# A change to a kernel

A Trainium2 kernel in raw Bass. Each change is traced through the code before it is run; then its result is given, and at the end why.

## The inputs

From the reference program:

~~~python
kernel_name = 'mk_dlrm_tower_d1_rec_r8_c82fa5'
~~~

The reference program's inputs, by name, type and shape:

~~~text
dense_ctx: float32 [2048, 16]
ids: int32 [2048, 32]
tbl_0: float32 [1000, 64]
tbl_1: float32 [125000, 64]
tbl_2: float32 [1250, 64]
tbl_3: float32 [1250, 64]
tbl_4: float32 [1250, 64]
tbl_5: float32 [125000, 64]
tbl_6: float32 [1000, 64]
tbl_7: float32 [12500, 64]
tbl_8: float32 [1250, 64]
tbl_9: float32 [12500, 64]
tbl_10: float32 [1000, 64]
tbl_11: float32 [12500, 64]
tbl_12: float32 [1000, 64]
tbl_13: float32 [12500, 64]
tbl_14: float32 [1000, 64]
tbl_15: float32 [125000, 64]
tbl_16: float32 [12500, 64]
tbl_17: float32 [1000, 64]
tbl_18: float32 [12500, 64]
tbl_19: float32 [1250, 64]
tbl_20: float32 [1250, 64]
tbl_21: float32 [1250, 64]
tbl_22: float32 [1000, 64]
tbl_23: float32 [1000, 64]
tbl_24: float32 [1000, 64]
tbl_25: float32 [12500, 64]
tbl_26: float32 [12500, 64]
tbl_27: float32 [1000, 64]
tbl_28: float32 [1250, 64]
tbl_29: float32 [1000, 64]
tbl_30: float32 [1250, 64]
tbl_31: float32 [1000, 64]
W_top1: float32 [512, 512]
b_top1: float32 [512]
W_top2: float32 [512, 256]
b_top2: float32 [256]
W_top3: float32 [256, 1]
~~~

## The kernel

This version passes the check below.

~~~python
from contextlib import ExitStack
import concourse.bass as bass
from concourse import mybir
P = 128
BATCH = 2048
FIELDS = 32
EMBED = 64
DENSE = 16
PAIRS = FIELDS * (FIELDS - 1) // 2
H1 = 512
H2 = 256
TILES = BATCH // P
CHUNK = 512
CT = CHUNK // P
CHUNKS = BATCH // CHUNK
K1 = (PAIRS + DENSE) // P
K2 = H1 // P
K3 = H2 // P
HALF = FIELDS // 2
RING = HALF - 1
W1_AT = 0
W2_AT = W1_AT + K1 * H1
W3_AT = W2_AT + K2 * H2
B1_AT = W3_AT + K3
B2_AT = B1_AT + K2
ID_AT = B2_AT + K3
WEIGHT_COLS = ID_AT + P
def pair_order():
    return [(i, (i + d) % FIELDS) for d in range(1, HALF) for i in range(FIELDS)] + [
        (i, i + HALF) for i in range(HALF)]
def build_program(nc, ids, dense, weights, tables, out):
    f32 = mybir.dt.float32
    f32r = mybir.dt.float32r
    i32 = mybir.dt.int32
    ALU = mybir.AluOpType
    ACT = mybir.ActivationFunctionType
    AX = mybir.AxisListType
    with ExitStack() as stack:
        hold = stack.enter_context
        ids_sb = hold(nc.sbuf_tensor([P, TILES, FIELDS], i32))
        dense_sb = hold(nc.sbuf_tensor([P, TILES, DENSE], f32))
        w_sb = hold(nc.sbuf_tensor([P, WEIGHT_COLS], f32))
        w1_hi = hold(nc.sbuf_tensor([P, K1, H1], f32r))
        w1_lo = hold(nc.sbuf_tensor([P, K1, H1], f32r))
        rows = hold(nc.sbuf_tensor([P, 2, CT * FIELDS, EMBED], f32))
        sums = hold(nc.sbuf_tensor([P, 2, CT, FIELDS + HALF], f32))
        z = hold(nc.sbuf_tensor([P, 2, CT, PAIRS + DENSE], f32))
        zt_hi = hold(nc.sbuf_tensor([P, K1, CHUNK], f32r))
        zt_lo = hold(nc.sbuf_tensor([P, K1, CHUNK], f32r))
        h1 = hold(nc.sbuf_tensor([P, K2, CHUNK], f32))
        h2 = hold(nc.sbuf_tensor([P, K3, CHUNK], f32))
        y_sb = hold(nc.sbuf_tensor([1, P, TILES], f32))
        zt_ps = hold(nc.psum_tensor([P, 2, CHUNK], f32))
        h_ps = hold(nc.psum_tensor([P, 4, CHUNK], f32))
        y_ps = hold(nc.psum_tensor([P, CHUNK], f32))
        ids_loaded = hold(nc.semaphore())
        dense_loaded = hold(nc.semaphore())
        weights_loaded = hold(nc.semaphore())
        w1_hi_ready = hold(nc.semaphore())
        w1_lo_ready = hold(nc.semaphore())
        rows_gathered_0 = hold(nc.semaphore())
        rows_gathered_1 = hold(nc.semaphore())
        rows_summed = hold(nc.semaphore())
        sums_extended = hold(nc.semaphore())
        z_ready = hold(nc.semaphore())
        dense_placed = hold(nc.semaphore())
        z_transposed = hold(nc.semaphore())
        zt_hi_ready = hold(nc.semaphore())
        zt_lo_ready = hold(nc.semaphore())
        layer1_done = hold(nc.semaphore())
        h1_ready = hold(nc.semaphore())
        layer2_done = hold(nc.semaphore())
        h2_ready = hold(nc.semaphore())
        layer3_done = hold(nc.semaphore())
        y_ready = hold(nc.semaphore())
        y_stored = hold(nc.semaphore())
        block = hold(nc.Block())
        rows_gathered = [rows_gathered_0, rows_gathered_1]
        w1 = w_sb[:, W1_AT:W2_AT].rearrange("p (k m) -> p k m", k=K1)
        w2 = w_sb[:, W2_AT:W3_AT].rearrange("p (k m) -> p k m", k=K2)
        w3 = w_sb[:, W3_AT:B1_AT]
        b1 = w_sb[:, B1_AT:B2_AT]
        b2 = w_sb[:, B2_AT:ID_AT]
        identity = w_sb[:, ID_AT:ID_AT + P]
        @block.sync
        def _(sp):
            sp.dma_start(ids_sb[:], ids.rearrange("(p t) f -> p t f", p=P)).then_inc(ids_loaded, 16)
            sp.dma_start(dense_sb[:], dense.rearrange("(p t) f -> p t f", p=P)).then_inc(dense_loaded, 16)
            sp.dma_start(w_sb[:], weights).then_inc(weights_loaded, 16)
            sp.wait_ge(y_ready, CHUNKS)
            sp.dma_start(out.rearrange("b o -> o b"), y_sb[0:1].rearrange("o p t -> o (p t)")).then_inc(y_stored, 16)
            sp.wait_ge(y_stored, 16)
        @block.gpsimd
        def _(pool):
            pool.wait_ge(ids_loaded, 16)
            for c in range(CHUNKS):
                if c >= 2:
                    pool.wait_ge(rows_summed, c - 1)
                for t in range(CT):
                    for f in range(FIELDS):
                        pool.indirect_dma_start(
                            rows[:, c % 2, t * FIELDS + f, :], None, tables[f],
                            bass.IndirectOffsetOnAxis(ap=ids_sb[:, c * CT + t, f:f + 1], axis=0),
                        ).then_inc(rows_gathered[c % 2], 16)
        @block.vector
        def _(dve):
            dve.wait_ge(w1_hi_ready, 1)
            nc.vector.tensor_tensor(w1_lo[:], w1, w1_hi[:].bitcast(f32), op=ALU.subtract).then_inc(w1_lo_ready, 1)
            for c in range(CHUNKS):
                s = sums[:, c % 2]
                dve.wait_ge(rows_gathered[c % 2], 16 * CT * FIELDS * (c // 2 + 1))
                nc.vector.tensor_reduce(s[:, :, 0:FIELDS], rows[:, c % 2].rearrange("p (t f) e -> p t f e", t=CT),
                                        axis=AX.X, op=ALU.add).then_inc(rows_summed, 1)
                dve.wait_ge(rows_summed, c + 1)
                nc.vector.tensor_copy(s[:, :, FIELDS:FIELDS + HALF], s[:, :, 0:HALF]).then_inc(sums_extended, 1)
                dve.wait_ge(sums_extended, c + 1)
                if c >= 2:
                    dve.wait_ge(z_transposed, K1 * (c - 1))
                for t in range(CT):
                    first = s[:, t, None, 0:FIELDS].to_broadcast([P, RING, FIELDS])
                    v = s[:, t, 1:1 + RING]
                    second = bass.AP(tensor=v.tensor, offset=v.offset, ap=[list(v.ap[0]), [1, RING], [1, FIELDS]])
                    nc.vector.tensor_tensor(z[:, c % 2, t, 0:RING * FIELDS].rearrange("p (d i) -> p d i", d=RING),
                                            first, second, op=ALU.mult)
                nc.vector.tensor_tensor(z[:, c % 2, :, RING * FIELDS:PAIRS], s[:, :, 0:HALF], s[:, :, HALF:FIELDS],
                                        op=ALU.mult).then_inc(z_ready, 1)
                for k in range(K1):
                    n = c * K1 + k
                    dve.wait_ge(zt_hi_ready, n + 1)
                    nc.vector.tensor_tensor(zt_lo[:, k], zt_ps[:, n % 2], zt_hi[:, k].bitcast(f32),
                                            op=ALU.subtract).then_inc(zt_lo_ready, 1)
        @block.scalar
        def _(act):
            act.wait_ge(weights_loaded, 16)
            nc.scalar.copy(w1_hi[:], w1).then_inc(w1_hi_ready, 1)
            act.wait_ge(dense_loaded, 16)
            for c in range(CHUNKS):
                if c >= 2:
                    act.wait_ge(z_transposed, K1 * (c - 1))
                nc.scalar.copy(z[:, c % 2, :, PAIRS:], dense_sb[:, c * CT:(c + 1) * CT, :]).then_inc(dense_placed, 1)
                for k in range(K1):
                    n = c * K1 + k
                    if k == 0 and c:
                        act.wait_ge(layer1_done, K2 * c)
                    act.wait_ge(z_transposed, n + 1)
                    nc.scalar.copy(zt_hi[:, k], zt_ps[:, n % 2]).then_inc(zt_hi_ready, 1)
                for m in range(K2):
                    n = c * K2 + m
                    if m == 0 and c:
                        act.wait_ge(layer2_done, K3 * c)
                    act.wait_ge(layer1_done, n + 1)
                    nc.scalar.activation(h1[:, m], h_ps[:, n % 2], ACT.Relu, bias=b1[:, m:m + 1]).then_inc(h1_ready, 1)
                for m in range(K3):
                    n = c * K3 + m
                    if m == 0 and c:
                        act.wait_ge(layer3_done, c)
                    act.wait_ge(layer2_done, n + 1)
                    nc.scalar.activation(h2[:, m], h_ps[:, 2 + m], ACT.Relu, bias=b2[:, m:m + 1]).then_inc(h2_ready, 1)
                act.wait_ge(layer3_done, c + 1)
                nc.scalar.copy(y_sb[0:1, :, c * CT:(c + 1) * CT].rearrange("o p t -> o t p"),
                               y_ps[0:1, :].rearrange("o (t p) -> o t p", t=CT)).then_inc(y_ready, 1)
        @block.tensor
        def _(pe):
            pe.wait_ge(weights_loaded, 16)
            for c in range(CHUNKS):
                pe.wait_ge(z_ready, c + 1)
                pe.wait_ge(dense_placed, c + 1)
                for k in range(K1):
                    n = c * K1 + k
                    if n >= 2:
                        pe.wait_ge(zt_lo_ready, n - 1)
                    for t in range(CT):
                        last = nc.tensor.transpose(zt_ps[:, n % 2, t * P:(t + 1) * P],
                                                   z[:, c % 2, t, k * P:(k + 1) * P], identity)
                    last.then_inc(z_transposed, 1)
                if c == 0:
                    pe.wait_ge(w1_lo_ready, 1)
                for m in range(K2):
                    n = c * K2 + m
                    if n >= 2:
                        pe.wait_ge(h1_ready, n - 1)
                    for k in range(K1):
                        if m == 0:
                            pe.wait_ge(zt_lo_ready, c * K1 + k + 1)
                        w_hi, w_lo = (w[:, k, m * P:(m + 1) * P] for w in (w1_hi, w1_lo))
                        nc.tensor.matmul(h_ps[:, n % 2], w_hi, zt_hi[:, k], start=k == 0, stop=False)
                        nc.tensor.matmul(h_ps[:, n % 2], w_hi, zt_lo[:, k], start=False, stop=False)
                        last = nc.tensor.matmul(h_ps[:, n % 2], w_lo, zt_hi[:, k], start=False, stop=k == K1 - 1)
                    last.then_inc(layer1_done, 1)
                for m in range(K3):
                    if c:
                        pe.wait_ge(h2_ready, K3 * (c - 1) + m + 1)
                    for k in range(K2):
                        pe.wait_ge(h1_ready, c * K2 + k + 1)
                        last = nc.tensor.matmul(h_ps[:, 2 + m], w2[:, k, m * P:(m + 1) * P], h1[:, k],
                                                start=k == 0, stop=k == K2 - 1)
                    last.then_inc(layer2_done, 1)
                if c:
                    pe.wait_ge(y_ready, c)
                for k in range(K3):
                    pe.wait_ge(h2_ready, c * K3 + k + 1)
                    last = nc.tensor.matmul(y_ps[0:1, :], w3[:, k:k + 1], h2[:, k], start=k == 0, stop=k == K3 - 1)
                last.then_inc(layer3_done, 1)
def kernel(**inputs):
    import numpy as _np
    import concourse.bacc as _bacc
    from concourse import mybir as _mybir
    from concourse.bass_utils import run_bass_kernel_spmd as _run
    nc = _bacc.Bacc("TRN2", target_bir_lowering=False, num_devices=1)
    arrays = {}
    def put(name, a):
        arrays[name] = a = _np.ascontiguousarray(a)
        return nc.dram_tensor(name, a.shape, _mybir.dt.from_np(a.dtype), kind="ExternalInput").ap()
    row_of = {}
    for i in range(FIELDS - 1):
        for j in range(i + 1, FIELDS):
            row_of[i, j] = row_of[j, i] = len(row_of) // 2
    order = [row_of[p] for p in pair_order()] + list(range(PAIRS, PAIRS + DENSE))
    def by_partition(w):
        w = _np.asarray(w).reshape(-1, P, w.shape[-1] if w.ndim > 1 else 1)
        return w.transpose(1, 0, 2).reshape(P, -1)
    weights = _np.concatenate(
        [by_partition(_np.asarray(inputs["W_top1"])[order])]
        + [by_partition(inputs[n]) for n in ("W_top2", "W_top3", "b_top1", "b_top2")]
        + [_np.eye(P, dtype=_np.float32)], axis=1)
    args = [put("ids", inputs["ids"]), put("dense_ctx", inputs["dense_ctx"]), put("weights", weights),
            [put(f"tbl_{f}", inputs[f"tbl_{f}"]) for f in range(FIELDS)],
            nc.dram_tensor("out", (BATCH, 1), _mybir.dt.float32, kind="ExternalOutput").ap()]
    build_program(nc, *args)
    r = _run(nc, [arrays], core_ids=[0])
    return r.results[0]["out"]
~~~

## The check

Each version is built for the chip and then run in the instruction-level simulator with its race detector on. The run must end, and the outputs must be finite and agree with the reference within bounds. A version can fail by a data race, a semaphore race, a deadlock, NaN or inf, wrong values, a read of memory that it has not written, or a refusal by the build. The simulator fills memory that was never written with NaN and refuses most reads of bytes that still belong to an earlier tile.

## Change 1, to the kernel above

~~~diff
--- before.py
+++ after.py
@@ -10,27 +10,75 @@
 H1 = 512
 H2 = 256
 TILES = BATCH // P
-CHUNK = 512
-CT = CHUNK // P
-CHUNKS = BATCH // CHUNK
 K1 = (PAIRS + DENSE) // P
 K2 = H1 // P
 K3 = H2 // P
 HALF = FIELDS // 2
 RING = HALF - 1
-W1_AT = 0
-W2_AT = W1_AT + K1 * H1
+VOCAB = [1000, 125000, 1250, 1250, 1250, 125000, 1000, 12500, 1250, 12500, 1000, 12500, 1000, 12500, 1000, 125000,
+         12500, 1000, 12500, 1250, 1250, 1250, 1000, 1000, 1000, 12500, 12500, 1000, 1250, 1000, 1250, 1000]
+SLOTS = [f for v in (1000, 1250, 12500, 125000) for f in range(FIELDS) if VOCAB[f] == v]
+CHUNK_TILES = [4, 4, 4, 2, 2]
+CHUNK_SELECTED = [0, 5, 5, 5, 5]
+CHUNKS = len(CHUNK_TILES)
+FIRST_TILE = [sum(CHUNK_TILES[:c]) for c in range(CHUNKS)]
+CT = max(CHUNK_TILES)
+CHUNK = CT * P
+A_SLOTS = VOCAB.count(1000)
+B_SLOTS = VOCAB.count(1250)
+SMALL = A_SLOTS + B_SLOTS
+MIDDLE = VOCAB.count(12500)
+M_SEL = max(CHUNK_SELECTED)
+A_GROUPS = A_SLOTS // 2
+B_GROUPS = (B_SLOTS + 1) // 2
+S_GROUPS = A_GROUPS + B_GROUPS
+SEL_SLOTS = SMALL + M_SEL
+LA, LB, LM = 16, 20, 98
+A_COLS = A_GROUPS * LA
+B_COLS = B_GROUPS * LB
+S_COLS = A_COLS + B_COLS
+V_SMALL = 2 * S_COLS
+RS_COLS = S_COLS + M_SEL * LM
+SHIFT = 17
+MULTIPLIER = {LA: 16384, LB: 13108, LM: 2675}
+for _length, _rows in ((LA, 1000), (LB, 1250), (LM, 12500)):
+    assert (_rows >> 1) * MULTIPLIER[_length] < 1 << 24
+    assert all(((r >> 1) * MULTIPLIER[_length]) >> SHIFT == r // _length for r in range(_rows))
+PIECES = [("a", 0, j * A_COLS // 2, A_COLS // 2) for j in range(2)]
+PIECES += [("b", 0, j * B_COLS // 2, B_COLS // 2) for j in range(2)]
+PIECES += [("m", m, j * LM // 2, LM // 2) for m in range(M_SEL) for j in range(2)]
+PIECE_SLOTS = 3
+PIECE_COLS = max(n for _, _, _, n in PIECES)
+SMALL_PIECES = 4
+W2_AT = 0
 W3_AT = W2_AT + K2 * H2
 B1_AT = W3_AT + K3
 B2_AT = B1_AT + K2
 ID_AT = B2_AT + K3
 WEIGHT_COLS = ID_AT + P
+GROUPS = S_GROUPS + M_SEL
+BANKS = 3
+def _hi(c):
+    return [("hi", c, g) for g in range(S_GROUPS + CHUNK_SELECTED[c])]
+def _mlp(c):
+    return [("l1", c, m) for m in range(K2)] + [("l2", c, m) for m in range(K3)] + [("l3", c, 0)]
+BANK_ORDER = _hi(0) + _hi(1) + _hi(2) + _mlp(0) + _hi(3) + _mlp(1) + _hi(4) + _mlp(2) + _mlp(3) + _mlp(4)
+BANK_USE = {use: n for n, use in enumerate(BANK_ORDER)}
+def _small(c):
+    return [("small", c, t) for t in range(CHUNK_TILES[c])]
+def _middle(c):
+    return [("middle", c, t) for t in range(CHUNK_TILES[c] if CHUNK_SELECTED[c] else 0)]
+CANDIDATE_ORDER = (_small(0) + _small(1) + _small(2) + _middle(1) + _small(3) + _middle(2) + _small(4) + _middle(3)
+                   + _middle(4))
+CANDIDATE_USE = {use: n for n, use in enumerate(CANDIDATE_ORDER)}
+BETWEEN = [_small(2), _small(3) + _middle(2), _small(4) + _middle(3), _middle(4), []]
 def pair_order():
     return [(i, (i + d) % FIELDS) for d in range(1, HALF) for i in range(FIELDS)] + [
         (i, i + HALF) for i in range(HALF)]
-def build_program(nc, ids, dense, weights, tables, out):
+def build_program(nc, ids, ids_by_slot, dense, w1, weights, selectors, multipliers, rows_a, rows_b, rows_m, tables, out):
     f32 = mybir.dt.float32
     f32r = mybir.dt.float32r
+    bf16 = mybir.dt.bfloat16
     i32 = mybir.dt.int32
     ALU = mybir.AluOpType
     ACT = mybir.ActivationFunctionType
@@ -38,169 +86,468 @@
     with ExitStack() as stack:
         hold = stack.enter_context
         ids_sb = hold(nc.sbuf_tensor([P, TILES, FIELDS], i32))
+        hi_int = hold(nc.sbuf_tensor([P, TILES, SEL_SLOTS], i32))
+        lo = hold(nc.sbuf_tensor([P, TILES, SEL_SLOTS], f32))
+        hi_by_slot = hold(nc.sbuf_tensor([SEL_SLOTS, BATCH], bf16))
+        selector = hold(nc.sbuf_tensor([SEL_SLOTS, GROUPS, P], bf16))
+        multiplier = hold(nc.sbuf_tensor([SEL_SLOTS, 1], f32))
+        pieces = hold(nc.sbuf_tensor([P, PIECE_SLOTS, PIECE_COLS, EMBED], f32))
+        row_sums = hold(nc.sbuf_tensor([P, RS_COLS], f32))
+        rest = hold(nc.sbuf_tensor([P, RS_COLS], f32))
+        small_parts = hold(nc.sbuf_tensor([P, 3, V_SMALL], bf16))
+        middle_parts = hold(nc.sbuf_tensor([P, 3, M_SEL * LM], bf16))
+        small_hot = hold(nc.sbuf_tensor([P, 2, S_GROUPS, CHUNK], bf16))
+        middle_hot = hold(nc.sbuf_tensor([P, 2, M_SEL, CHUNK], bf16))
+        lo_hot = hold(nc.sbuf_tensor([P, CT, V_SMALL], bf16))
+        picked = hold(nc.sbuf_tensor([P, CT, V_SMALL], f32))
+        picked_middle = hold(nc.sbuf_tensor([P, 2, M_SEL, LM], bf16))
+        lane64 = hold(nc.sbuf_tensor([P, 1], f32))
+        lane128 = hold(nc.sbuf_tensor([P, 1], f32))
+        count_small = hold(nc.sbuf_tensor([P, V_SMALL], bf16))
+        count_middle = hold(nc.sbuf_tensor([P, LM], f32))
+        gathered_even = hold(nc.sbuf_tensor([P, CT * (FIELDS - SMALL), EMBED], f32))
+        gathered_odd = hold(nc.sbuf_tensor([P, CT * (FIELDS - SMALL - CHUNK_SELECTED[1]), EMBED], f32))
+        sums = hold(nc.sbuf_tensor([P, 2, CT, FIELDS + HALF], f32))
         dense_sb = hold(nc.sbuf_tensor([P, TILES, DENSE], f32))
         w_sb = hold(nc.sbuf_tensor([P, WEIGHT_COLS], f32))
         w1_hi = hold(nc.sbuf_tensor([P, K1, H1], f32r))
         w1_lo = hold(nc.sbuf_tensor([P, K1, H1], f32r))
-        rows = hold(nc.sbuf_tensor([P, 2, CT * FIELDS, EMBED], f32))
-        sums = hold(nc.sbuf_tensor([P, 2, CT, FIELDS + HALF], f32))
         z = hold(nc.sbuf_tensor([P, 2, CT, PAIRS + DENSE], f32))
         zt_hi = hold(nc.sbuf_tensor([P, K1, CHUNK], f32r))
         zt_lo = hold(nc.sbuf_tensor([P, K1, CHUNK], f32r))
         h1 = hold(nc.sbuf_tensor([P, K2, CHUNK], f32))
         h2 = hold(nc.sbuf_tensor([P, K3, CHUNK], f32))
-        y_sb = hold(nc.sbuf_tensor([1, P, TILES], f32))
+        y_sb = hold(nc.sbuf_tensor([1, 2, CHUNK], f32))
         zt_ps = hold(nc.psum_tensor([P, 2, CHUNK], f32))
-        h_ps = hold(nc.psum_tensor([P, 4, CHUNK], f32))
-        y_ps = hold(nc.psum_tensor([P, CHUNK], f32))
-        ids_loaded = hold(nc.semaphore())
-        dense_loaded = hold(nc.semaphore())
-        weights_loaded = hold(nc.semaphore())
-        w1_hi_ready = hold(nc.semaphore())
-        w1_lo_ready = hold(nc.semaphore())
-        rows_gathered_0 = hold(nc.semaphore())
-        rows_gathered_1 = hold(nc.semaphore())
-        rows_summed = hold(nc.semaphore())
-        sums_extended = hold(nc.semaphore())
-        z_ready = hold(nc.semaphore())
-        dense_placed = hold(nc.semaphore())
-        z_transposed = hold(nc.semaphore())
-        zt_hi_ready = hold(nc.semaphore())
-        zt_lo_ready = hold(nc.semaphore())
-        layer1_done = hold(nc.semaphore())
-        h1_ready = hold(nc.semaphore())
-        layer2_done = hold(nc.semaphore())
-        h2_ready = hold(nc.semaphore())
-        layer3_done = hold(nc.semaphore())
-        y_ready = hold(nc.semaphore())
-        y_stored = hold(nc.semaphore())
+        bank_ps = hold(nc.psum_tensor([P, BANKS, CHUNK], f32))
+        cand_ps = hold(nc.psum_tensor([P, 2, 512], f32))
+        ids_loaded = hold(nc.semaphore("ids_loaded"))
+        ids_by_slot_loaded = hold(nc.semaphore("ids_by_slot_loaded"))
+        multipliers_loaded = hold(nc.semaphore("multipliers_loaded"))
+        selectors_loaded = hold(nc.semaphore("selectors_loaded"))
+        dense_loaded = hold(nc.semaphore("dense_loaded"))
+        w1_loaded = hold(nc.semaphore("w1_loaded"))
+        weights_loaded = hold(nc.semaphore("weights_loaded"))
+        piece_loaded = [hold(nc.semaphore(f"piece_loaded_{s}")) for s in range(PIECE_SLOTS)]
+        piece_summed = hold(nc.semaphore("piece_summed"))
+        constants_ready = hold(nc.semaphore("constants_ready"))
+        parts_cleared = hold(nc.semaphore("parts_cleared"))
+        hi_steps = hold(nc.semaphore("hi_steps"))
+        lo_steps = hold(nc.semaphore("lo_steps"))
+        hi_ready = hold(nc.semaphore("hi_ready"))
+        selector_ready = hold(nc.semaphore("selector_ready"))
+        split_steps = hold(nc.semaphore("split_steps"))
+        parts_ready = hold(nc.semaphore("parts_ready"))
+        hot_ready = hold(nc.semaphore("hot_ready"))
+        lo_hot_ready = hold(nc.semaphore("lo_hot_ready"))
+        candidates_ready = hold(nc.semaphore("candidates_ready"))
+        candidates_read = hold(nc.semaphore("candidates_read"))
+        rows_gathered = [hold(nc.semaphore(f"rows_gathered_{c}")) for c in range(CHUNKS)]
+        small_summed = hold(nc.semaphore("small_summed"))
+        rows_summed = hold(nc.semaphore("rows_summed"))
+        sums_extended = hold(nc.semaphore("sums_extended"))
+        w1_hi_ready = hold(nc.semaphore("w1_hi_ready"))
+        w1_lo_ready = hold(nc.semaphore("w1_lo_ready"))
+        z_ready = hold(nc.semaphore("z_ready"))
+        dense_placed = hold(nc.semaphore("dense_placed"))
+        z_transposed = hold(nc.semaphore("z_transposed"))
+        zt_hi_ready = hold(nc.semaphore("zt_hi_ready"))
+        zt_lo_ready = hold(nc.semaphore("zt_lo_ready"))
+        bank_filled = hold(nc.semaphore("bank_filled"))
+        bank_read = hold(nc.semaphore("bank_read"))
+        y_stored = [hold(nc.semaphore(f"y_stored_{s}")) for s in range(2)]
         block = hold(nc.Block())
-        rows_gathered = [rows_gathered_0, rows_gathered_1]
-        w1 = w_sb[:, W1_AT:W2_AT].rearrange("p (k m) -> p k m", k=K1)
         w2 = w_sb[:, W2_AT:W3_AT].rearrange("p (k m) -> p k m", k=K2)
         w3 = w_sb[:, W3_AT:B1_AT]
         b1 = w_sb[:, B1_AT:B2_AT]
         b2 = w_sb[:, B2_AT:ID_AT]
         identity = w_sb[:, ID_AT:ID_AT + P]
+        slot_ids = z[0:SEL_SLOTS, 0].rearrange("p t k -> p (t k)").bitcast(i32)
+        selectors_in = z[0:SEL_SLOTS, 1].rearrange("p t k -> p (t k)")
+        def gathered(c):
+            n = FIELDS - SMALL - CHUNK_SELECTED[c]
+            buffer = (gathered_even, gathered_odd)[c % 2]
+            return buffer[:, 0:CHUNK_TILES[c] * n, :].rearrange("p (t f) e -> p t f e", t=CHUNK_TILES[c])
         @block.sync
         def _(sp):
+            def load_piece(n):
+                kind, m, first, cols = PIECES[n]
+                source = {"a": rows_a, "b": rows_b}[kind] if kind != "m" else rows_m[m]
+                if n >= PIECE_SLOTS:
+                    sp.wait_ge(piece_summed, n - PIECE_SLOTS + 1)
+                sp.dma_start(pieces[:, n % PIECE_SLOTS, 0:cols, :].rearrange("p c e -> p (c e)"),
+                             source[:, first * EMBED:(first + cols) * EMBED]).then_inc(piece_loaded[n % PIECE_SLOTS], 16)
             sp.dma_start(ids_sb[:], ids.rearrange("(p t) f -> p t f", p=P)).then_inc(ids_loaded, 16)
+            sp.dma_start(slot_ids[:, 0:BATCH], ids_by_slot).then_inc(ids_by_slot_loaded, 16)
+            load_piece(0)
+            load_piece(1)
+            load_piece(2)
+            sp.dma_start(w_sb[:], weights).then_inc(weights_loaded, 16)
+            sp.dma_start(h1[:].rearrange("p k m -> p (k m)"), w1).then_inc(w1_loaded, 16)
             sp.dma_start(dense_sb[:], dense.rearrange("(p t) f -> p t f", p=P)).then_inc(dense_loaded, 16)
-            sp.dma_start(w_sb[:], weights).then_inc(weights_loaded, 16)
-            sp.wait_ge(y_ready, CHUNKS)
-            sp.dma_start(out.rearrange("b o -> o b"), y_sb[0:1].rearrange("o p t -> o (p t)")).then_inc(y_stored, 16)
-            sp.wait_ge(y_stored, 16)
+            for n in range(3, len(PIECES)):
+                load_piece(n)
+            for c in range(CHUNKS):
+                n = CHUNK_TILES[c] * P
+                first = FIRST_TILE[c] * P
+                sp.wait_ge(bank_read, BANK_USE["l3", c, 0] + 1)
+                sp.dma_start(out[:, first:first + n], y_sb[0:1, c % 2, 0:n]).then_inc(y_stored[c % 2], 16)
+            sp.wait_ge(y_stored[0], 16 * ((CHUNKS + 1) // 2))
+            sp.wait_ge(y_stored[1], 16 * (CHUNKS // 2))
         @block.gpsimd
         def _(pool):
+            for h in range(2):
+                nc.gpsimd.iota(lane64[h * 64:h * 64 + 64, :], [[0, 1]], 0, 1,
+                               allow_small_or_imprecise_dtypes=True).then_inc(constants_ready, 1)
+            pool.wait_ge(constants_ready, 2)
+            nc.gpsimd.iota(lane128[:], [[0, 1]], 0, 1, allow_small_or_imprecise_dtypes=True).then_inc(constants_ready, 1)
+            nc.gpsimd.iota(count_small[:, 0:2 * A_COLS], [[0, 2 * A_GROUPS], [1, LA]], 0, 0,
+                           allow_small_or_imprecise_dtypes=True).then_inc(constants_ready, 1)
+            nc.gpsimd.iota(count_small[:, 2 * A_COLS:], [[0, 2 * B_GROUPS], [1, LB]], 0, 0,
+                           allow_small_or_imprecise_dtypes=True).then_inc(constants_ready, 1)
+            nc.gpsimd.iota(count_middle[:], [[1, LM]], 0, 0,
+                           allow_small_or_imprecise_dtypes=True).then_inc(constants_ready, 1)
             pool.wait_ge(ids_loaded, 16)
             for c in range(CHUNKS):
                 if c >= 2:
                     pool.wait_ge(rows_summed, c - 1)
-                for t in range(CT):
-                    for f in range(FIELDS):
+                for t in range(CHUNK_TILES[c]):
+                    for n, slot in enumerate(range(SMALL + CHUNK_SELECTED[c], FIELDS)):
                         pool.indirect_dma_start(
-                            rows[:, c % 2, t * FIELDS + f, :], None, tables[f],
-                            bass.IndirectOffsetOnAxis(ap=ids_sb[:, c * CT + t, f:f + 1], axis=0),
-                        ).then_inc(rows_gathered[c % 2], 16)
+                            gathered(c)[:, t, n, :], None, tables[slot],
+                            bass.IndirectOffsetOnAxis(ap=ids_sb[:, FIRST_TILE[c] + t, slot:slot + 1], axis=0),
+                        ).then_inc(rows_gathered[c], 16)
         @block.vector
         def _(dve):
-            dve.wait_ge(w1_hi_ready, 1)
-            nc.vector.tensor_tensor(w1_lo[:], w1, w1_hi[:].bitcast(f32), op=ALU.subtract).then_inc(w1_lo_ready, 1)
-            for c in range(CHUNKS):
+            def sum_piece(n):
+                kind, m, first, cols = PIECES[n]
+                at = {"a": 0, "b": A_COLS, "m": S_COLS + m * LM}[kind] + first
+                dve.wait_ge(piece_loaded[n % PIECE_SLOTS], 16 * (n // PIECE_SLOTS + 1))
+                nc.vector.tensor_reduce(row_sums[:, at:at + cols], pieces[:, n % PIECE_SLOTS, 0:cols, :],
+                                        axis=AX.X, op=ALU.add).then_inc(piece_summed, 1)
+            def split(regions, parts, step):
+                for r in range(3):
+                    source = row_sums if r == 0 else rest
+                    for p0, p1, src, dst, n in regions:
+                        nc.vector.tensor_copy(parts[p0:p1, r, dst:dst + n],
+                                              source[p0:p1, src:src + n]).then_inc(split_steps, 1)
+                    step += len(regions)
+                    dve.wait_ge(split_steps, step)
+                    if r < 2:
+                        for p0, p1, src, dst, n in regions:
+                            nc.vector.tensor_tensor(rest[p0:p1, src:src + n], source[p0:p1, src:src + n],
+                                                    parts[p0:p1, r, dst:dst + n],
+                                                    op=ALU.subtract).then_inc(split_steps, 1)
+                        step += len(regions)
+                        dve.wait_ge(split_steps, step)
+                dve.sem_inc(parts_ready, 1)
+                return step
+            def make_hot(c):
+                n = CHUNK_TILES[c] * P
+                nt = CHUNK_TILES[c]
+                t0 = FIRST_TILE[c]
+                for h0, slots, groups, length in ((0, 0, A_SLOTS, LA), (2 * A_COLS, A_SLOTS, 2 * B_GROUPS, LB)):
+                    nc.vector.tensor_tensor(
+                        lo_hot[:, 0:nt, h0:h0 + groups * length].rearrange("p t (f l) -> p t f l", l=length),
+                        count_small[:, None, h0:h0 + groups * length].to_broadcast(
+                            [P, nt, groups * length]).rearrange("p t (f l) -> p t f l", l=length),
+                        lo[:, t0:t0 + nt, slots:slots + groups, None].to_broadcast([P, nt, groups, length]),
+                        op=ALU.is_equal).then_inc(lo_hot_ready, 1)
+                last = BANK_USE[_hi(c)[-1]]
+                dve.wait_ge(bank_read, last + 1)
+                hot = small_hot[:, c % 2, :, 0:n]
+                nc.vector.tensor_scalar(hot, hot, lane64[:], None, op0=ALU.is_equal).then_inc(hot_ready, 1)
+                if CHUNK_SELECTED[c]:
+                    hot = middle_hot[:, c % 2, 0:CHUNK_SELECTED[c], 0:n]
+                    nc.vector.tensor_scalar(hot, hot, lane128[:], None, op0=ALU.is_equal).then_inc(hot_ready, 1)
+            def pick_small(c):
+                nt = CHUNK_TILES[c]
                 s = sums[:, c % 2]
-                dve.wait_ge(rows_gathered[c % 2], 16 * CT * FIELDS * (c // 2 + 1))
-                nc.vector.tensor_reduce(s[:, :, 0:FIELDS], rows[:, c % 2].rearrange("p (t f) e -> p t f e", t=CT),
-                                        axis=AX.X, op=ALU.add).then_inc(rows_summed, 1)
+                dve.wait_ge(lo_hot_ready, 2 * c + 2)
+                for t in range(nt):
+                    n = CANDIDATE_USE["small", c, t]
+                    dve.wait_ge(candidates_ready, n + 1)
+                    nc.vector.tensor_tensor(picked[:, t], lo_hot[:, t], cand_ps[:, n % 2, 0:V_SMALL],
+                                            op=ALU.mult).then_inc(candidates_read, 1)
+                dve.wait_ge(candidates_read, CANDIDATE_USE["small", c, nt - 1] + 1)
+                nc.vector.tensor_reduce(
+                    s[:, 0:nt, 0:A_SLOTS],
+                    picked[:, 0:nt, 0:2 * A_COLS].rearrange("p t (f l) -> p t f l", l=LA), axis=AX.X, op=ALU.add
+                ).then_inc(small_summed, 1)
+                nc.vector.tensor_reduce(
+                    s[:, 0:nt, A_SLOTS:SMALL],
+                    picked[:, 0:nt, 2 * A_COLS:2 * A_COLS + B_SLOTS * LB].rearrange("p t (f l) -> p t f l", l=LB),
+                    axis=AX.X, op=ALU.add).then_inc(small_summed, 1)
+            def pick_middle(c):
+                for t in range(CHUNK_TILES[c]):
+                    n = CANDIDATE_USE["middle", c, t]
+                    dve.wait_ge(candidates_read, n - 1)
+                    dve.wait_ge(candidates_ready, n + 1)
+                    for m in range(CHUNK_SELECTED[c]):
+                        slot = SMALL + m
+                        last = nc.vector.scalar_tensor_tensor(
+                            picked_middle[:, n % 2, m], count_middle[:], lo[:, FIRST_TILE[c] + t, slot:slot + 1],
+                            cand_ps[:, n % 2, m * LM:(m + 1) * LM], op0=ALU.is_equal, op1=ALU.mult,
+                            accum_out=sums[:, c % 2, t, slot:slot + 1])
+                    last.then_inc(candidates_read, 1)
+            def multiply_pairs(c):
+                nt = CHUNK_TILES[c]
+                s = sums[:, c % 2, 0:nt]
+                first_gathered = SMALL + CHUNK_SELECTED[c]
+                dve.wait_ge(rows_gathered[c], 16 * nt * (FIELDS - first_gathered))
+                nc.vector.tensor_reduce(s[:, :, first_gathered:FIELDS], gathered(c), axis=AX.X,
+                                        op=ALU.add).then_inc(rows_summed, 1)
+                dve.wait_ge(small_summed, 2 * c + 2)
+                nc.vector.tensor_copy(s[:, :, FIELDS:FIELDS + HALF], s[:, :, 0:HALF]).then_inc(sums_extended, 1)
                 dve.wait_ge(rows_summed, c + 1)
-                nc.vector.tensor_copy(s[:, :, FIELDS:FIELDS + HALF], s[:, :, 0:HALF]).then_inc(sums_extended, 1)
+                if CHUNK_SELECTED[c]:
+                    dve.wait_ge(candidates_read, CANDIDATE_USE["middle", c, nt - 1] + 1)
                 dve.wait_ge(sums_extended, c + 1)
                 if c >= 2:
                     dve.wait_ge(z_transposed, K1 * (c - 1))
-                for t in range(CT):
-                    first = s[:, t, None, 0:FIELDS].to_broadcast([P, RING, FIELDS])
-                    v = s[:, t, 1:1 + RING]
-                    second = bass.AP(tensor=v.tensor, offset=v.offset, ap=[list(v.ap[0]), [1, RING], [1, FIELDS]])
-                    nc.vector.tensor_tensor(z[:, c % 2, t, 0:RING * FIELDS].rearrange("p (d i) -> p d i", d=RING),
-                                            first, second, op=ALU.mult)
-                nc.vector.tensor_tensor(z[:, c % 2, :, RING * FIELDS:PAIRS], s[:, :, 0:HALF], s[:, :, HALF:FIELDS],
+                row = s.ap[0]
+                pitch = FIELDS + HALF
+                first = bass.AP(tensor=s.tensor, offset=s.offset, ap=[list(row), [pitch, nt], [0, RING], [1, FIELDS]])
+                second = bass.AP(tensor=s.tensor, offset=s.offset + 1,
+                                 ap=[list(row), [pitch, nt], [1, RING], [1, FIELDS]])
+                nc.vector.tensor_tensor(
+                    z[:, c % 2, 0:nt, 0:RING * FIELDS].rearrange("p t (d i) -> p t d i", d=RING),
+                    first, second, op=ALU.mult).then_inc(z_ready, 1)
+                nc.vector.tensor_tensor(z[:, c % 2, 0:nt, RING * FIELDS:PAIRS], s[:, :, 0:HALF], s[:, :, HALF:FIELDS],
                                         op=ALU.mult).then_inc(z_ready, 1)
+            def split_z(c):
+                cols = CHUNK_TILES[c] * P
                 for k in range(K1):
                     n = c * K1 + k
                     dve.wait_ge(zt_hi_ready, n + 1)
-                    nc.vector.tensor_tensor(zt_lo[:, k], zt_ps[:, n % 2], zt_hi[:, k].bitcast(f32),
-                                            op=ALU.subtract).then_inc(zt_lo_ready, 1)
+                    nc.vector.tensor_tensor(zt_lo[:, k, 0:cols], zt_ps[:, n % 2, 0:cols],
+                                            zt_hi[:, k, 0:cols].bitcast(f32), op=ALU.subtract).then_inc(zt_lo_ready, 1)
+            nc.vector.memset(small_parts[:], 0.0).then_inc(parts_cleared, 1)
+            dve.wait_ge(ids_by_slot_loaded, 16)
+            halves = slot_ids[:, 0:BATCH]
+            nc.vector.tensor_scalar(halves, halves, 1, None, op0=ALU.logical_shift_right).then_inc(hi_steps, 1)
+            dve.wait_ge(hi_steps, 1)
+            dve.wait_ge(multipliers_loaded, 16)
+            nc.vector.tensor_scalar(halves, halves, multiplier[:], None, op0=ALU.mult).then_inc(hi_steps, 1)
+            dve.wait_ge(hi_steps, 2)
+            nc.vector.tensor_scalar(halves, halves, SHIFT, None, op0=ALU.logical_shift_right).then_inc(hi_steps, 1)
+            dve.wait_ge(ids_loaded, 16)
+            nc.vector.tensor_scalar(hi_int[:], ids_sb[:, :, 0:SEL_SLOTS], 1, None,
+                                    op0=ALU.logical_shift_right).then_inc(lo_steps, 1)
+            dve.wait_ge(lo_steps, 1)
+            classes = ((0, A_SLOTS, LA), (A_SLOTS, SMALL, LB), (SMALL, SEL_SLOTS, LM))
+            for s0, s1, length in classes:
+                nc.vector.tensor_scalar(hi_int[:, :, s0:s1], hi_int[:, :, s0:s1], float(MULTIPLIER[length]), None,
+                                        op0=ALU.mult).then_inc(lo_steps, 1)
+            dve.wait_ge(lo_steps, 4)
+            nc.vector.tensor_scalar(hi_int[:], hi_int[:], SHIFT, None, op0=ALU.logical_shift_right).then_inc(lo_steps, 1)
+            dve.wait_ge(lo_steps, 5)
+            for s0, s1, length in classes:
+                nc.vector.scalar_tensor_tensor(lo[:, :, s0:s1], hi_int[:, :, s0:s1], float(-length),
+                                               ids_sb[:, :, s0:s1], op0=ALU.mult, op1=ALU.add).then_inc(lo_steps, 1)
+            for n in range(SMALL_PIECES):
+                sum_piece(n)
+            dve.wait_ge(piece_summed, SMALL_PIECES)
+            dve.wait_ge(parts_cleared, 1)
+            step = split([(h * 64, h * 64 + 64, src, dst + h * n, n)
+                          for src, dst, n in ((0, 0, A_COLS), (A_COLS, 2 * A_COLS, B_COLS)) for h in range(2)],
+                         small_parts, 0)
+            dve.wait_ge(lo_steps, 8)
+            dve.wait_ge(constants_ready, 6)
+            make_hot(0)
+            pick_small(0)
+            make_hot(1)
+            pick_small(1)
+            sum_piece(4)
+            sum_piece(5)
+            dve.wait_ge(w1_hi_ready, 1)
+            nc.vector.tensor_tensor(w1_lo[:], h1[:], w1_hi[:].bitcast(f32), op=ALU.subtract).then_inc(w1_lo_ready, 1)
+            multiply_pairs(0)
+            split_z(0)
+            make_hot(2)
+            pick_small(2)
+            for n in range(6, len(PIECES)):
+                sum_piece(n)
+            dve.wait_ge(piece_summed, len(PIECES))
+            split([(0, P, S_COLS, 0, M_SEL * LM)], middle_parts, step)
+            pick_middle(1)
+            multiply_pairs(1)
+            split_z(1)
+            make_hot(3)
+            pick_small(3)
+            pick_middle(2)
+            multiply_pairs(2)
+            split_z(2)
+            make_hot(4)
+            pick_small(4)
+            pick_middle(3)
+            multiply_pairs(3)
+            split_z(3)
+            pick_middle(4)
+            multiply_pairs(4)
+            split_z(4)
         @block.scalar
         def _(act):
-            act.wait_ge(weights_loaded, 16)
-            nc.scalar.copy(w1_hi[:], w1).then_inc(w1_hi_ready, 1)
-            act.wait_ge(dense_loaded, 16)
-            for c in range(CHUNKS):
+            def copy_hi(c):
+                cols = CHUNK_TILES[c] * P
+                if c >= 2:
+                    act.wait_ge(candidates_ready, CANDIDATE_USE[_small(c - 2)[-1]] + 1)
+                    if CHUNK_SELECTED[c - 2]:
+                        act.wait_ge(candidates_ready, CANDIDATE_USE[_middle(c - 2)[-1]] + 1)
+                for use in _hi(c):
+                    n, g = BANK_USE[use], use[2]
+                    to = small_hot[:, c % 2, g, 0:cols] if g < S_GROUPS else middle_hot[:, c % 2, g - S_GROUPS, 0:cols]
+                    act.wait_ge(bank_filled, n + 1)
+                    nc.scalar.copy(to, bank_ps[:, n % BANKS, 0:cols]).then_inc(bank_read, 1)
+            def run_chunk(c):
+                nt, t0 = CHUNK_TILES[c], FIRST_TILE[c]
+                cols = nt * P
                 if c >= 2:
                     act.wait_ge(z_transposed, K1 * (c - 1))
-                nc.scalar.copy(z[:, c % 2, :, PAIRS:], dense_sb[:, c * CT:(c + 1) * CT, :]).then_inc(dense_placed, 1)
+                nc.scalar.copy(z[:, c % 2, 0:nt, PAIRS:], dense_sb[:, t0:t0 + nt, :]).then_inc(dense_placed, 1)
                 for k in range(K1):
                     n = c * K1 + k
-                    if k == 0 and c:
-                        act.wait_ge(layer1_done, K2 * c)
                     act.wait_ge(z_transposed, n + 1)
-                    nc.scalar.copy(zt_hi[:, k], zt_ps[:, n % 2]).then_inc(zt_hi_ready, 1)
+                    nc.scalar.copy(zt_hi[:, k, 0:cols], zt_ps[:, n % 2, 0:cols]).then_inc(zt_hi_ready, 1)
                 for m in range(K2):
-                    n = c * K2 + m
-                    if m == 0 and c:
-                        act.wait_ge(layer2_done, K3 * c)
-                    act.wait_ge(layer1_done, n + 1)
-                    nc.scalar.activation(h1[:, m], h_ps[:, n % 2], ACT.Relu, bias=b1[:, m:m + 1]).then_inc(h1_ready, 1)
+                    n = BANK_USE["l1", c, m]
+                    act.wait_ge(bank_filled, n + 1)
+                    nc.scalar.activation(h1[:, m, 0:cols], bank_ps[:, n % BANKS, 0:cols], ACT.Relu,
+                                         bias=b1[:, m:m + 1]).then_inc(bank_read, 1)
                 for m in range(K3):
-                    n = c * K3 + m
-                    if m == 0 and c:
-                        act.wait_ge(layer3_done, c)
-                    act.wait_ge(layer2_done, n + 1)
-                    nc.scalar.activation(h2[:, m], h_ps[:, 2 + m], ACT.Relu, bias=b2[:, m:m + 1]).then_inc(h2_ready, 1)
-                act.wait_ge(layer3_done, c + 1)
-                nc.scalar.copy(y_sb[0:1, :, c * CT:(c + 1) * CT].rearrange("o p t -> o t p"),
-                               y_ps[0:1, :].rearrange("o (t p) -> o t p", t=CT)).then_inc(y_ready, 1)
+                    n = BANK_USE["l2", c, m]
+                    act.wait_ge(bank_filled, n + 1)
+                    nc.scalar.activation(h2[:, m, 0:cols], bank_ps[:, n % BANKS, 0:cols], ACT.Relu,
+                                         bias=b2[:, m:m + 1]).then_inc(bank_read, 1)
+                n = BANK_USE["l3", c, 0]
+                act.wait_ge(bank_filled, n + 1)
+                if c >= 2:
+                    act.wait_ge(y_stored[c % 2], 16 * (c // 2))
+                nc.scalar.copy(y_sb[0:1, c % 2, 0:cols], bank_ps[0:1, n % BANKS, 0:cols]).then_inc(bank_read, 1)
+            act.dma_start(selectors_in, selectors).then_inc(selectors_loaded, 16)
+            act.dma_start(multiplier[:], multipliers).then_inc(multipliers_loaded, 16)
+            act.wait_ge(selectors_loaded, 16)
+            nc.scalar.copy(selector[:].rearrange("p g l -> p (g l)"), selectors_in).then_inc(selector_ready, 1)
+            act.wait_ge(hi_steps, 3)
+            nc.scalar.copy(hi_by_slot[:], slot_ids[:, 0:BATCH]).then_inc(hi_ready, 1)
+            copy_hi(0)
+            act.wait_ge(w1_loaded, 16)
+            nc.scalar.copy(w1_hi[:], h1[:]).then_inc(w1_hi_ready, 1)
+            copy_hi(1)
+            copy_hi(2)
+            act.wait_ge(dense_loaded, 16)
+            act.wait_ge(hi_ready, 1)
+            act.wait_ge(weights_loaded, 16)
+            act.wait_ge(w1_lo_ready, 1)
+            run_chunk(0)
+            copy_hi(3)
+            run_chunk(1)
+            copy_hi(4)
+            run_chunk(2)
+            run_chunk(3)
+            run_chunk(4)
         @block.tensor
         def _(pe):
-            pe.wait_ge(weights_loaded, 16)
-            for c in range(CHUNKS):
-                pe.wait_ge(z_ready, c + 1)
+            def take_bank(n):
+                if n >= BANKS:
+                    pe.wait_ge(bank_read, n - BANKS + 1)
+                return bank_ps[:, n % BANKS]
+            def broadcast_hi(c):
+                first, cols = FIRST_TILE[c] * P, CHUNK_TILES[c] * P
+                for use in _hi(c):
+                    bank = take_bank(BANK_USE[use])
+                    nc.tensor.matmul(bank[:, 0:cols], selector[:, use[2], :], hi_by_slot[:, first:first + cols],
+                                     start=True, stop=True).then_inc(bank_filled, 1)
+            def select(use):
+                kind, c, t = use
+                n = CANDIDATE_USE[use]
+                if n >= 2:
+                    pe.wait_ge(candidates_read, n - 1)
+                made = sum(1 + (CHUNK_SELECTED[x] > 0) for x in range(c)) + (1 if kind == "small" else 2)
+                pe.wait_ge(hot_ready, made)
+                pe.wait_ge(parts_ready, 1 if kind == "small" else 2)
+                bank = cand_ps[:, n % 2]
+                lanes = slice(t * P, (t + 1) * P)
+                if kind == "small":
+                    for g in range(S_GROUPS):
+                        if g < A_GROUPS:
+                            at, pitch, length, col = 0, A_COLS, LA, g * LA
+                        else:
+                            at, pitch, length, col = 2 * A_COLS, B_COLS, LB, (g - A_GROUPS) * LB
+                        for r in range(3):
+                            to, by = (x[:, at:at + 2 * pitch].rearrange("p (h c) -> p h c", h=2)[:, :, col:col + length]
+                                      for x in (bank, small_parts[:, r]))
+                            last = nc.tensor.matmul(to, small_hot[:, c % 2, g, lanes], by, start=r == 0, stop=r == 2)
+                else:
+                    for m in range(CHUNK_SELECTED[c]):
+                        for r in range(3):
+                            last = nc.tensor.matmul(bank[:, m * LM:(m + 1) * LM], middle_hot[:, c % 2, m, lanes],
+                                                    middle_parts[:, r, m * LM:(m + 1) * LM], start=r == 0, stop=r == 2)
+                last.then_inc(candidates_ready, 1)
+            def run_chunk(c):
+                nt = CHUNK_TILES[c]
+                cols = nt * P
+                between = list(BETWEEN[c])
+                steps = K2 + K3
+                def fill(step):
+                    for use in between[len(between) * step // steps:len(between) * (step + 1) // steps]:
+                        select(use)
+                pe.wait_ge(z_ready, 2 * c + 2)
                 pe.wait_ge(dense_placed, c + 1)
                 for k in range(K1):
                     n = c * K1 + k
                     if n >= 2:
                         pe.wait_ge(zt_lo_ready, n - 1)
-                    for t in range(CT):
+                    for t in range(nt):
                         last = nc.tensor.transpose(zt_ps[:, n % 2, t * P:(t + 1) * P],
                                                    z[:, c % 2, t, k * P:(k + 1) * P], identity)
                     last.then_inc(z_transposed, 1)
-                if c == 0:
-                    pe.wait_ge(w1_lo_ready, 1)
                 for m in range(K2):
-                    n = c * K2 + m
-                    if n >= 2:
-                        pe.wait_ge(h1_ready, n - 1)
+                    bank = take_bank(BANK_USE["l1", c, m])[:, 0:cols]
                     for k in range(K1):
                         if m == 0:
                             pe.wait_ge(zt_lo_ready, c * K1 + k + 1)
                         w_hi, w_lo = (w[:, k, m * P:(m + 1) * P] for w in (w1_hi, w1_lo))
-                        nc.tensor.matmul(h_ps[:, n % 2], w_hi, zt_hi[:, k], start=k == 0, stop=False)
-                        nc.tensor.matmul(h_ps[:, n % 2], w_hi, zt_lo[:, k], start=False, stop=False)
-                        last = nc.tensor.matmul(h_ps[:, n % 2], w_lo, zt_hi[:, k], start=False, stop=k == K1 - 1)
-                    last.then_inc(layer1_done, 1)
+                        z_hi, z_lo = zt_hi[:, k, 0:cols], zt_lo[:, k, 0:cols]
+                        nc.tensor.matmul(bank, w_hi, z_hi, start=k == 0, stop=False)
+                        nc.tensor.matmul(bank, w_hi, z_lo, start=False, stop=False)
+                        last = nc.tensor.matmul(bank, w_lo, z_hi, start=False, stop=k == K1 - 1)
+                    last.then_inc(bank_filled, 1)
+                    fill(m)
                 for m in range(K3):
-                    if c:
-                        pe.wait_ge(h2_ready, K3 * (c - 1) + m + 1)
+                    bank = take_bank(BANK_USE["l2", c, m])[:, 0:cols]
                     for k in range(K2):
-                        pe.wait_ge(h1_ready, c * K2 + k + 1)
-                        last = nc.tensor.matmul(h_ps[:, 2 + m], w2[:, k, m * P:(m + 1) * P], h1[:, k],
+                        pe.wait_ge(bank_read, BANK_USE["l1", c, k] + 1)
+                        last = nc.tensor.matmul(bank, w2[:, k, m * P:(m + 1) * P], h1[:, k, 0:cols],
                                                 start=k == 0, stop=k == K2 - 1)
-                    last.then_inc(layer2_done, 1)
-                if c:
-                    pe.wait_ge(y_ready, c)
+                    last.then_inc(bank_filled, 1)
+                    fill(K2 + m)
+                bank = take_bank(BANK_USE["l3", c, 0])
                 for k in range(K3):
-                    pe.wait_ge(h2_ready, c * K3 + k + 1)
-                    last = nc.tensor.matmul(y_ps[0:1, :], w3[:, k:k + 1], h2[:, k], start=k == 0, stop=k == K3 - 1)
-                last.then_inc(layer3_done, 1)
+                    pe.wait_ge(bank_read, BANK_USE["l2", c, k] + 1)
+                    last = nc.tensor.matmul(bank[0:1, 0:cols], w3[:, k:k + 1], h2[:, k, 0:cols],
+                                            start=k == 0, stop=k == K3 - 1)
+                last.then_inc(bank_filled, 1)
+            pe.wait_ge(selector_ready, 1)
+            pe.wait_ge(hi_ready, 1)
+            broadcast_hi(0)
+            broadcast_hi(1)
+            for use in _small(0):
+                select(use)
+            broadcast_hi(2)
+            for use in _small(1):
+                select(use)
+            pe.wait_ge(weights_loaded, 16)
+            pe.wait_ge(w1_lo_ready, 1)
+            run_chunk(0)
+            for use in _middle(1):
+                select(use)
+            broadcast_hi(3)
+            run_chunk(1)
+            broadcast_hi(4)
+            run_chunk(2)
+            run_chunk(3)
+            run_chunk(4)
 def kernel(**inputs):
     import numpy as _np
     import concourse.bacc as _bacc
@@ -211,21 +558,50 @@
     def put(name, a):
         arrays[name] = a = _np.ascontiguousarray(a)
         return nc.dram_tensor(name, a.shape, _mybir.dt.from_np(a.dtype), kind="ExternalInput").ap()
+    tables = [_np.asarray(inputs[f"tbl_{f}"]) for f in SLOTS]
+    def streamed(slots, halves, lanes, length):
+        groups = len(slots) // halves
+        a = _np.zeros((halves, groups, lanes * length, EMBED), _np.float32)
+        for n, slot in enumerate(slots):
+            if slot is not None:
+                a[n // groups, n % groups, :len(tables[slot])] = tables[slot]
+        a = a.reshape(halves, groups, lanes, length, EMBED).transpose(0, 2, 1, 3, 4)
+        return a.reshape(halves * lanes, groups * length * EMBED)
     row_of = {}
     for i in range(FIELDS - 1):
         for j in range(i + 1, FIELDS):
             row_of[i, j] = row_of[j, i] = len(row_of) // 2
-    order = [row_of[p] for p in pair_order()] + list(range(PAIRS, PAIRS + DENSE))
+    order = [row_of[SLOTS[i], SLOTS[j]] for i, j in pair_order()] + list(range(PAIRS, PAIRS + DENSE))
     def by_partition(w):
         w = _np.asarray(w).reshape(-1, P, w.shape[-1] if w.ndim > 1 else 1)
         return w.transpose(1, 0, 2).reshape(P, -1)
     weights = _np.concatenate(
-        [by_partition(_np.asarray(inputs["W_top1"])[order])]
-        + [by_partition(inputs[n]) for n in ("W_top2", "W_top3", "b_top1", "b_top2")]
+        [by_partition(inputs[n]) for n in ("W_top2", "W_top3", "b_top1", "b_top2")]
         + [_np.eye(P, dtype=_np.float32)], axis=1)
-    args = [put("ids", inputs["ids"]), put("dense_ctx", inputs["dense_ctx"]), put("weights", weights),
-            [put(f"tbl_{f}", inputs[f"tbl_{f}"]) for f in range(FIELDS)],
-            nc.dram_tensor("out", (BATCH, 1), _mybir.dt.float32, kind="ExternalOutput").ap()]
-    build_program(nc, *args)
+    selectors = _np.zeros((SEL_SLOTS, GROUPS * P), _np.float32)
+    multipliers = _np.zeros((SEL_SLOTS, 1), _np.float32)
+    for slot in range(SEL_SLOTS):
+        if slot < A_SLOTS:
+            h, g, length = slot // A_GROUPS, slot % A_GROUPS, LA
+        elif slot < SMALL:
+            h, g, length = (slot - A_SLOTS) // B_GROUPS, A_GROUPS + (slot - A_SLOTS) % B_GROUPS, LB
+        else:
+            h, g, length = 0, S_GROUPS + slot - SMALL, LM
+        first = g * P + h * 64
+        selectors[slot, first:first + (64 if slot < SMALL else P)] = 1
+        multipliers[slot, 0] = MULTIPLIER[length]
+    ids = _np.asarray(inputs["ids"])[:, SLOTS]
+    by_slot = ids[:, :SEL_SLOTS].T.reshape(SEL_SLOTS, P, TILES).transpose(0, 2, 1).reshape(SEL_SLOTS, BATCH)
+    gathered_tables = [put(f"table_{s}", tables[s]) if s >= SMALL + min(CHUNK_SELECTED) else None
+                       for s in range(FIELDS)]
+    build_program(
+        nc, put("ids", ids), put("ids_by_slot", by_slot), put("dense_ctx", inputs["dense_ctx"]),
+        put("w1", by_partition(_np.asarray(inputs["W_top1"])[order])), put("weights", weights),
+        put("selectors", selectors), put("multipliers", multipliers),
+        put("rows_a", streamed(list(range(A_SLOTS)), 2, 64, LA)),
+        put("rows_b", streamed(list(range(A_SLOTS, SMALL)) + [None], 2, 64, LB)),
+        [put(f"rows_m{m}", streamed([SMALL + m], 1, P, LM)) for m in range(M_SEL)],
+        gathered_tables,
+        nc.dram_tensor("out", (1, BATCH), _mybir.dt.float32, kind="ExternalOutput").ap())
     r = _run(nc, [arrays], core_ids=[0])
-    return r.results[0]["out"]
+    return r.results[0]["out"].reshape(TILES, P).T.reshape(BATCH, 1)
~~~

### Trace

1. Hunks, in order.
 - Constants: vocabularies, slot order, five chunks of 4, 4, 4, 2, 2 tiles, `BANK_ORDER` and `CANDIDATE_ORDER`.
 - Allocations: `rows` goes; row pieces, parts, hot matrices and two smaller gather buffers arrive. `bank_ps` has 3 banks and `cand_ps` 2. `slot_ids` and `selectors_in` alias `z`, and W1 is staged in `h1`.
 - SP: a ring of 3 piece slots and a store per chunk. Pool: iotas and fewer gathers. DVE: index arithmetic, splits, picks. ACT: `copy_hi` and `run_chunk`. PE: `broadcast_hi` and `select`.
 - Host: streamed tables, selectors, reordered ids and output.

2. Sizes. VOCAB holds twelve 1000s, nine 1250s, eight 12500s and three 125000s. So SMALL=21, SEL_SLOTS=26, S_GROUPS=11, GROUPS=16, A_COLS=96, B_COLS=100, V_SMALL=392 and RS_COLS=686. Per partition, pieces take 38400 bytes, the hot pair 32768, z, zt and w1 16384 each, the gathers 17408; the total is about 198200 against about 212992 usable. PSUM takes 2+3+2=7 banks. A candidate bank needs 392 or 5*98=490 of its 512 columns. It fits.

3. Are the aliases large enough and free in time? `z[0:SEL_SLOTS, 0]` is 4*512=2048 words, matching BATCH and GROUPS*P. `h1` is 4*512, matching K1*H1. The last read of `slot_ids` is ACT's `hi_by_slot` copy. PE waits `hi_ready` before any candidate, and DVE needs candidates in `pick_small(0)` before `multiply_pairs(0)`; ACT itself has `act.wait_ge(hi_ready, 1)`. The selectors in `z[1]` are covered through `selector_ready` in the same way. `h1` is next written in `run_chunk(0)`, after `act.wait_ge(w1_lo_ready, 1)`, so both W1 readers are finished.

4. Index arithmetic. 499*16384, 624*13108 and 6249*2675=16716075 all stay below 2^24, so the fp32 multiply is exact. The high parts reach at most 62, 62 and 127, exact in bf16. `hi_steps` serialises three in-place operations; `lo_steps` reaches 1, 4, 5, 8, and each wait names that value. The multiplier is waited on by `multipliers_loaded`. Its 26 partitions start with the data's, at 0.

5. Table layout. Half h, group g, lane, length: column slot*16+l for A, and 192+slot*20+l for B. `split` writes lanes 0:64 and 64:128 to opposite column halves, and the memset clears the rest, waited by `parts_cleared`. The absent tenth B slot is zeros; its `lo` comes from slot 21, which is written, and the reduction reads only B_SLOTS. Each split makes 5 phases: 4 regions give 20 increments, and the second continues from step 20 with 1 region. Every copy and subtract is waited on before its result is read.

6. Pieces: 14 of them. Piece 3 waits `piece_summed` 1, piece 13 waits 11. `piece_loaded[n % 3]` has one load in flight, since the next load in a slot follows the sum that waited on the former. DVE sums 4 and 5 before chunk 0's pairs and 6 to 13 after `pick_small(2)`. Weights, W1 and dense are queued ahead of load 3, so SP's blocking does not withhold them.

7. Bank order. PE issues hi0 (0-10), hi1 (11-26), hi2 (27-42), mlp0 (43-49), hi3 (50-65), mlp1, hi4, mlp2 and onward; ACT reads in the same order. Use 43 waits `bank_read` 41, hence use 40, the last holder of bank 1, is read. Only ACT increments `bank_read`, in order.

8. Candidate order. PE: small0 (0-3), small1 (4-7), small2 (8-11) within chunk 0, middle1 (12-15), then small3 and middle2 within chunk 1, small4 and middle3 within chunk 2, middle4 within chunk 3. DVE picks in that same sequence. Use 4 waits `candidates_read` 3, so use 2 on its bank is consumed. `hot_ready` counts 1; 2,3; 4,5; 6,7; 8,9; `made` for small3 is 1+2+2+1=6, which agrees.

9. Is there a cycle? ACT's `copy_hi(2)` waits small0, which PE issues before `broadcast_hi(2)`. Small0 needs `make_hot(0)`, which needs `bank_read` 11. PE's small2 inside chunk 0 needs `make_hot(2)`, issued after `split_z(0)`, whose inputs precede layer 1. ACT's `copy_hi(3)` waits middle1, which PE issues before hi3; middle1 needs the second `parts_ready`, reached after `pick_small(2)`. Small3 needs `make_hot(3)` after `split_z(1)`; ACT's hi3 copies and chunk 1's zt copies do not wait on it. `copy_hi(4)` waits middle2, finished in PE's chunk 1. Each wait points backwards.

10. Removed waits: `layer1_done`, `layer2_done` and `layer3_done` guarded zt_hi, h1 and h2. Is zt_hi now overwritten early? ACT enters chunk c only after `bank_filled` for chunk c-1's l3, and the Trainium skill states that matmuls complete in program order, so all earlier layer reads are over. DVE's zt_lo write follows `zt_hi_ready` from that point. zt_ps keeps its two-behind wait, closing it for both readers.

11. Reuse on DVE. `lo_hot` is rewritten after `candidates_read` confirmed its readers. `picked` is rewritten after `lo_hot_ready`, a completion later than the reduction on the in-order queue. `sums` of parity 0 returns in `pick_small(2)`, after `split_z(0)` needed PE's transposes of those products. Pair columns reach 1+14+31=46, within 48, extended from small slots and waited by `sums_extended`; middle columns are covered by `candidates_read`.

12. PSUM accumulation. Each small group runs r=0,1,2 before the next starts. The Trainium skill says the start flag clears written-bits over the bank but not data, so finished columns survive. Layer groups use other banks. DVE operations take one PSUM input each; patterns have at most three free dimensions; split's 64-lane operands share their start partition.

13. `accum_out` of `scalar_tensor_tensor`: the elementwise output is bf16, but the sum goes to an fp32 column. One nonzero term matches, so the sum is that term. That the accumulator overwrites the column rather than adding to it rests on the builder, which is not printed; nothing seen contradicts it.

14. Gathers: chunk 0 has 4*11=44 rows, later chunks at most 24; `rows_gathered[c]` is waited at 16 times the count, and buffer reuse waits `rows_summed` c-1. Output slot c%2 is rewritten only after `y_stored[c % 2]` at 16*(c//2). Column t*128+p is undone by the host's reshape and transpose. Both agree.

15. Weighing: no certain fault appears. The riskiest new access is the aliasing of `z` by `slot_ids`, closed by `act.wait_ge(hi_ready, 1)` and PE's matching wait. Residual doubt lies with the iota shapes and `accum_out` in the builder. The forecast is a pass.

Verdict before the run: it passes the check (chance of passing: 82 in 100).

### Result

The version passed the check.

## Why change 1 passed

A near version failed with a data race:

~~~text
RaceCondition: Serialization hazard (Pool instruction with Q7 core 0 writing SBUF partitions 64-79 then Pool instruction with Q7 core 4 writing SBUF partitions 64-79): the earlier instruction is Pool instruction #7 and engine Pool is only synchronized with Pool instructions through #4 when the current instruction issues; two Q7 cores both reading, or both writing, the same 16 SBUF partitions at the same time can corrupt data and hang the Pool engine (seen on trn2 hardware). Make the Pool engine wait for the earlier instruction's completion before it issues the current one.
Earlier instruction:
[cut]
~~~

From that version to this one:

~~~diff
--- before.py
+++ after.py
@@ -101,5 +101,5 @@
         lo_hot = hold(nc.sbuf_tensor([P, CT, V_SMALL], bf16))
         picked = hold(nc.sbuf_tensor([P, CT, V_SMALL], f32))
-        picked_middle = hold(nc.sbuf_tensor([P, LM], f32))
+        picked_middle = hold(nc.sbuf_tensor([P, 2, M_SEL, LM], bf16))
         lane64 = hold(nc.sbuf_tensor([P, 1], f32))
         lane128 = hold(nc.sbuf_tensor([P, 1], f32))
@@ -200,4 +200,5 @@
                 nc.gpsimd.iota(lane64[h * 64:h * 64 + 64, :], [[0, 1]], 0, 1,
                                allow_small_or_imprecise_dtypes=True).then_inc(constants_ready, 1)
+            pool.wait_ge(constants_ready, 2)
             nc.gpsimd.iota(lane128[:], [[0, 1]], 0, 1, allow_small_or_imprecise_dtypes=True).then_inc(constants_ready, 1)
             nc.gpsimd.iota(count_small[:, 0:2 * A_COLS], [[0, 2 * A_GROUPS], [1, LA]], 0, 0,
@@ -281,9 +282,10 @@
                 for t in range(CHUNK_TILES[c]):
                     n = CANDIDATE_USE["middle", c, t]
+                    dve.wait_ge(candidates_read, n - 1)
                     dve.wait_ge(candidates_ready, n + 1)
                     for m in range(CHUNK_SELECTED[c]):
                         slot = SMALL + m
                         last = nc.vector.scalar_tensor_tensor(
-                            picked_middle[:], count_middle[:], lo[:, FIRST_TILE[c] + t, slot:slot + 1],
+                            picked_middle[:, n % 2, m], count_middle[:], lo[:, FIRST_TILE[c] + t, slot:slot + 1],
                             cand_ps[:, n % 2, m * LM:(m + 1) * LM], op0=ALU.is_equal, op1=ALU.mult,
                             accum_out=sums[:, c % 2, t, slot:slot + 1])
~~~

The easiest place to break is the start of the Pool block. The second `lane64` iota starts at partition 64, so, counting Q7 cores from the operand's start partition, core 0 writes partitions 64-79. The `lane128` iota starts at 0, so core 4 writes 64-79. The two write different tensors, so no data dependency shows the conflict.

The near version had no wait between them. Its message names exactly these cores and partitions and says the earlier instruction is Pool #7, with Pool synchronized only through #4. The cut message does not print the two lines, but the second `lane64` iota is the only printed Pool compute instruction that starts at partition 64, so it is the earlier one. Each of the four later iotas starts at 0 and so has core 4 on 64-79; `lane128` is the first of them, and the added wait stands before all four.

The passing version adds `pool.wait_ge(constants_ready, 2)`. Only the two `lane64` iotas increment that semaphore before it, so 2 means both finished. The later iotas all start at partition 0, so each core keeps its own partitions.

The deciding rule comes from the message: two Q7 cores must not both write the same 16 partitions at once. The Trainium skill's GPSIMD page agrees that consecutive Pool instructions are no barrier between cores.

The other hunks give `picked_middle` separate slots and a wait. The message does not speak of them, and their absence alone is not run. The pass is a simulator result.

The trace in hindsight. The forecast was right, but not for the deciding reason: no step looks at `pool.wait_ge(constants_ready, 2)` or at which cores write partitions 64-79. Step 15 ranks the `z` alias riskiest, and step 1 reduces the Pool block to "iotas and fewer gathers". Step 11 also leaves out the reuse of `picked_middle`.

Recounted: 38400 bytes of pieces, about 198200 bytes in all, 14 pieces, bank use 43 waiting for 41, and `made` of 6 for small3.

Step 13 rests on unprinted builder behaviour for `accum_out`. The pass settles in the simulator that the values come out within bounds and that the build accepts the iota shapes; the chip is not run.

To carry over. When Pool compute instructions with different start partitions follow one another, map each Q7 core to its partitions from the operand's start, even across different tensors, and look for a wait on completion where two cores share 16 partitions.
